# A change to a kernel

A Trainium2 kernel in raw Bass. Each change is traced through the code before it is run; then its result is given, and at the end why.

## The inputs

The reference program's inputs, by name, type and shape:

~~~text
x: float32 [8, 1024, 128]
adj: int32 [1024, 1024]
L0_gnn_Wq: float32 [128, 128]
L0_gnn_bq: float32 [128]
L0_gnn_Wk: float32 [128, 128]
L0_gnn_bk: float32 [128]
L0_gnn_Wv: float32 [128, 128]
L0_gnn_bv: float32 [128]
L0_gnn_Wo: float32 [128, 128]
L0_gnn_bo: float32 [128]
L0_gnn_gamma: float32 [128]
L0_gnn_beta: float32 [128]
L0_ffn_Wg: float32 [128, 8]
L0_ffn_bg: float32 [8]
L0_ffn_bias: float32 [8]
L0_ffn_W1: float32 [8, 128, 256]
L0_ffn_b1: float32 [8, 256]
L0_ffn_W2: float32 [8, 256, 128]
L0_ffn_b2: float32 [8, 128]
~~~

## The kernel

This version passes the check below. Parts that the changes do not touch are left out, as marked.

~~~python
from contextlib import ExitStack
import numpy as np
import concourse.bass as bass
from concourse import mybir
F32 = mybir.dt.float32
F32R = mybir.dt.float32r
BF16 = mybir.dt.bfloat16
I32 = mybir.dt.int32
ALU = mybir.AluOpType
ACT = mybir.ActivationFunctionType
AX = mybir.AxisListType
P = 128
B, N, D = 8, 1024, 128
H = 4
DH = D // H
TB = N // P
TILES = B * TB
QC = 512
NQ = N // QC
G = NQ * TB
E, HID = 8, 256
HC = HID // P
CH = B * N // QC
TC = QC // P
EPS = 1e-5
LOW = float(np.exp(np.float32(-10.0)))
HIGH = float(np.exp(np.float32(10.0)))
QK_PIECES = ((0, 0), (1, 0), (1, 1), (0, 1))
EXP_LN_SET = "natural_log_exp_and_others"
SCALE = float(DH) ** -0.5
STACK_DMAS = 2 * H * 4
STQ_DMAS = H * 4
ADDS = G - NQ
def adds_to(g):
    return g - g // TB
def build(nc, t):
    ctx = ExitStack()
    with ctx:
        def sb(name, shape, dt=F32, where=ctx):
            return where.enter_context(nc.sbuf_tensor(name, shape, dt))
        def sem(name):
            return ctx.enter_context(nc.semaphore(name))
        ident = sb("ident", [P, P])
        identb = sb("identb", [P, P], BF16)
        ones = sb("ones", [P, P])
        xall = sb("xall", [P, TILES, D])
        neghalf = sb("neghalf", [P, TILES])
# ... lines 48 to 50 left out
        wg = sb("wg", [P, E])
        gbias = sb("gbias", [P, E])
        gbias2 = sb("gbias2", [P, E])
        att = ExitStack()
        stack = [[sb(f"stack_{n}{i}", [P, H, N], F32R, att) for n in "qk"] for i in range(2)]
        bound = sb("bound", [P, TB, N], F32, att)
        probs = [sb(f"probs{i}", [P, H, QC], F32, att) for i in range(2)]
        xn = sb("xn", [P, TB, D], F32, att)
        xnb = [sb(f"xnb{i}", [P, TB, D], F32, att) for i in range(2)]
        xT = sb("xT", [P, N], F32, att)
        parts = [[sb(f"part_{n}{s}", [P, N], F32R, att) for s in ("hi", "lo")] for n in "qk"]
# ... lines 62 to 82 left out
        x2T = sb("x2T", [P, CH, QC])
        x2s = sb("x2s", [P, 2, QC])
        x2 = sb("x2", [P, 2, TC, D])
        w1 = sb("w1", [P, E, HID])
        w2 = sb("w2", [P, E, HC, D])
        b1 = sb("b1", [P, E, HC])
        b2 = sb("b2", [1, E, D])
        hid = [sb(f"hid{i}", [P, HC, QC]) for i in range(2)]
        st3 = sb("st3", [P, 2, TC, 6])
        mv3 = sb("mv3", [P, 2, TC, 2])
        rstd3 = sb("rstd3", [P, 2, TC])
        shift3 = sb("shift3", [P, 2, TC])
        logit = sb("logit", [P, TILES, E])
        rank8 = sb("rank8", [P, E])
        eq = sb("eq", [P, TILES, E])
        one1 = sb("one1", [P, TILES, E])
        one2 = sb("one2", [P, TILES, E])
        top = sb("top", [P, 7, TILES])
        comb = sb("comb", [P, TILES, E])
        sc = [ctx.enter_context(nc.psum_tensor(f"scores{i}", [P, 2, QC], F32)) for i in range(2)]
        pctx = [ctx.enter_context(nc.psum_tensor(f"pctx{i}", [P, QC], F32)) for i in range(2)]
        pden = ctx.enter_context(nc.psum_tensor("pden", [P, QC], F32))
        misc = ctx.enter_context(nc.psum_tensor("misc", [P, QC], F32))
        mask_banks = [sc[i][:, k, :].bitcast(BF16) for i in range(2) for k in range(2)]
        s_x0, s_x, s_adj, s_w, s_fw = (sem(f"s_{n}_loaded") for n in ("x0", "x", "adj", "w", "fw"))
        s_stk = [sem(f"s_stack{i}") for i in range(2)]
        s_stq = [sem(f"s_stack_q_end{i}") for i in range(2)]
# ... lines 110 to 113 left out
        s_st1, s_r1, s_xn, s_xb = sem("s_stats1"), sem("s_rstd1"), sem("s_xn"), sem("s_xn_bo")
# ... lines 115 to 117 left out
        s_V, s_Ve = sem("s_v"), sem("s_v_copied")
        s_S, s_e, s_p, s_U = sem("s_scores"), sem("s_exp"), sem("s_probs"), sem("s_pctx")
        s_den, s_ln, s_R, s_pc, s_add = (sem(f"s_{n}") for n in ("pden", "lnden", "rden", "part_ctx", "ctxs"))
        s_O, s_res = sem("s_oproj"), sem("s_res")
        s_st2, s_r2, s_ln2, s_x1 = sem("s_stats2"), sem("s_rstd2"), sem("s_ln2"), sem("s_x1")
        s_c1, s_c2 = sem("s_aggr1"), sem("s_aggr2")
        s_c3, s_st3, s_r3, s_x2 = sem("s_aggr3"), sem("s_stats3"), sem("s_rstd3"), sem("s_x2")
        s_lg, s_k, s_r8, s_dst = sem("s_logits"), sem("s_top2_steps"), sem("s_rank8"), sem("s_phase2")
        s_x2T, s_x2Te, s_g, s_gd = sem("s_x2T"), sem("s_x2T_copied"), sem("s_gates"), sem("s_comb")
        s_d, s_d2 = sem("s_dlogit"), sem("s_edlogit")
        s_up, s_h, s_y, s_acc, s_o = (sem(f"s_{n}") for n in ("up", "hidden", "y", "acc", "out"))
        block = ctx.enter_context(nc.Block())
        def batches(eng, batch):
            batch(0, 0, 0)
            with eng.Fori(0, (B - 2) // 2) as i:
                batch(i * 2 + 1, i, 1)
                batch(i * 2 + 2, i + 1, 0)
            batch(B - 1, (B - 1) // 2, 1)
        first = lambda b: isinstance(b, int) and b == 0
        last = lambda b: isinstance(b, int) and b == B - 1
        def wait_apart(eng, semaphore, count):
            eng.wait_ge(semaphore, count)
            if not isinstance(count, int):
                eng.nop(nofuse=True)
        def chunks(eng, chunk):
            chunk(0, 0)
            chunk(1, 1)
            with eng.Fori(1, CH // 2) as i:
                chunk(i * 2, 0)
                chunk(i * 2 + 1, 1)
        @block.sync
        def _(sp):
# ... lines 150 to 171 left out
            def batch(b, half, par):
                if not last(b):
                    stacks(b + 1, half + (1 if par else 0), 1 - par)
            stacks(0, 0, 0)
            batches(sp, batch)
            sp.wait_ge(s_U, B * G)
            sp.wait_ge(s_x1, B * NQ)
            sp.wait_ge(s_res, B * NQ)
            sp.dma_start(w1[:, :, :], t["L0_ffn_W1"].rearrange("e d f -> d e f")).then_inc(s_fw, 16)
            sp.dma_start(w2[:, :, :, :], t["L0_ffn_W2"].rearrange("e (c p) d -> p e c d", p=P)).then_inc(s_fw, 16)
            sp.dma_start(b1[:, :, :], t["L0_ffn_b1"].rearrange("e (c p) -> p e c", p=P),
                         allow_slow_non_contiguous=True).then_inc(s_fw, 16)
            sp.dma_start(b2[:, :, :], t["L0_ffn_b2"].rearrange("(a e) d -> a e d", a=1)).then_inc(s_fw, 16)
            sp.dma_start(wg[:, :], t["L0_ffn_Wg"]).then_inc(s_fw, 16)
            sp.dma_start(gbias[:, :], t["L0_ffn_bg"].partition_broadcast(P)).then_inc(s_fw, 16)
            sp.dma_start(gbias2[:, :], t["L0_ffn_bias"].partition_broadcast(P)).then_inc(s_fw, 16)
            ov = t["out"].rearrange("b (n p) d -> p (b n) d", p=P)
            with sp.Fori(0, CH) as c:
                sp.wait_ge(s_acc, (c + 1) * (E * TC))
# ... lines 191 to 193 left out
        def _(pool):
# ... lines 195 to 253 left out
            def batch(b, half, par):
# ... lines 255 to 272 left out
            pool.wait_ge(s_x0, 16)
# ... lines 274 to 286 left out
            def norm3(c, j):
                pool.wait_ge(s_st3, c + 1)
                pool.tensor_tensor(rstd3[:, j, :], mv3[:, j, :, 1], neghalf[:, 0:TC], ALU.pow).then_inc(s_r3, 1)
                pool.wait_ge(s_r3, c * 2 + 1)
                pool.tensor_tensor(shift3[:, j, :], mv3[:, j, :, 0], rstd3[:, j, :], ALU.mult).then_inc(s_r3, 1)
            chunks(pool, norm3)
        @block.tensor
        def _(pe):
# ... lines 295 to 422 left out
            pe.wait_ge(s_fw, 7 * 16)
            def gates(c, j):
                pe.wait_ge(s_x2, c + 1)
                if not (isinstance(c, int) and c < 2):
                    pe.wait_ge(s_x2Te, c * 2 - 2)
                for n in range(TC):
                    q = pe.transpose(sc[j][:, 0, P * n:P * (n + 1)], x2[:, j, n, :], ident[:, :])
                q.then_inc(s_x2T, 1)
                pe.wait_ge(s_x2Te, c * 2 + 2)
                if not (isinstance(c, int) and c < 2):
                    pe.wait_ge(s_lg, c - 1)
                for n in range(TC):
                    q = pe.matmul(pctx[j][:, E * n:E * (n + 1)], x2s[:, j, P * n:P * (n + 1)], wg[:, :],
                                  start=True, stop=True)
                q.then_inc(s_g, 1)
            chunks(pe, gates)
            pe.wait_ge(s_gd, 1)
            def experts(c):
                for e in range(E + 1):
                    if e < E:
                        if not (isinstance(c, int) and e < 2):
                            pe.wait_ge(s_h, c * (E * HC) + max(e - 1, 0) * HC)
                        for k in range(HC):
                            q = pe.matmul(sc[e % 2][:, k, :], w1[:, e, P * k:P * (k + 1)],
                                          x2T[:, bass.ds(c, 1), :], start=True, stop=True)
                        q.then_inc(s_up, 1)
                    if e > 0:
                        f = e - 1
                        y, hd = pctx[f % 2], hid[f % 2]
                        pe.wait_ge(s_h, c * (E * HC) + e * HC)
                        if not (isinstance(c, int) and f < 2):
                            pe.wait_ge(s_acc, c * (E * TC) + max(f - 1, 0) * TC)
                        for n in range(TC):
                            for k in range(HC):
                                pe.matmul(y[:, P * n:P * (n + 1)], hd[:, k, P * n:P * (n + 1)],
                                          w2[:, f, k, :], start=(k == 0), stop=False)
                            q = pe.matmul(y[:, P * n:P * (n + 1)], ones[0:1, 0:P], b2[0:1, f, :],
                                          start=False, stop=True)
                        q.then_inc(s_y, 1)
            experts(0)
            with pe.Fori(1, CH) as c:
                experts(c)
        @block.scalar
        def _(act):
# ... lines 467 to 534 left out
            act.wait_ge(s_fw, 7 * 16)
            def evacuate(c, j):
                act.wait_ge(s_x2T, c + 1)
                if not (isinstance(c, int) and c < 2):
                    act.wait_ge(s_g, c - 1)
                act.activation(x2s[:, j, :], sc[j][:, 0, :], ACT.Copy).then_inc(s_x2Te, 1)
                act.activation(x2T[:, bass.ds(c, 1), :], sc[j][:, 0, :], ACT.Copy).then_inc(s_x2Te, 1)
                act.wait_ge(s_g, c + 1)
                act.activation(logit[:, bass.ds(c * TC, TC), :],
                               pctx[j][:, 0:TC * E].rearrange("p (n e) -> p n e", n=TC), ACT.Copy).then_inc(s_lg, 1)
            chunks(act, evacuate)
            act.wait_ge(s_d, 1)
            act.activation(top[:, 5, :], top[:, 4, :], ACT.Exp).then_inc(s_d2, 1)
            def relu(c):
                for e in range(E):
                    act.wait_ge(s_up, c * E + e + 1)
                    if not (isinstance(c, int) and e < 2):
                        act.wait_ge(s_y, c * E + max(e - 1, 0))
                    for k in range(HC):
                        act.activation(hid[e % 2][:, k, :], sc[e % 2][:, k, :], ACT.Relu,
                                       bias=b1[:, e, k:k + 1]).then_inc(s_h, 1)
            relu(0)
            with act.Fori(1, CH) as c:
                relu(c)
        @block.vector
        def _(dve):
# ... lines 561 to 574 left out
            def fixup(mv, done):
                dve.tensor_scalar(mv[:, :, 0], mv[:, :, 0], -1.0, None, ALU.mult)
                dve.tensor_scalar(mv[:, :, 1], mv[:, :, 1], EPS, None, ALU.add).then_inc(done, 1)
# ... lines 578 to 670 left out
            dve.wait_ge(s_x1, B * NQ)
            dve.wait_ge(s_fw, 7 * 16)
            def norm3(c, j):
                dve.wait_ge(s_r3, c * 2 + 2)
                if not (isinstance(c, int) and c < 2):
                    dve.wait_ge(s_x2T, c - 1)
                for n in range(TC):
                    q = dve.tensor_scalar(x2[:, j, n, :], xall[:, bass.ds(c * TC + n, 1), :], rstd3[:, j, n:n + 1],
                                          shift3[:, j, n:n + 1], ALU.mult, ALU.add)
                q.then_inc(s_x2, 1)
            def stats3(c, j):
                for n in range(TC):
                    q = dve.bn_stats(st3[:, j, n, :], xall[:, bass.ds(c * TC + n, 1), :])
                q.then_inc(s_c3, 1)
                wait_apart(dve, s_c3, c * 2 + 1)
                for n in range(TC):
                    q = dve.bn_aggr(mv3[:, j, n, :], st3[:, j, n, :])
                q.then_inc(s_c3, 1)
                dve.wait_ge(s_c3, c * 2 + 2)
                fixup(mv3[:, j, :, :], s_st3)
            def chunk3(c, j):
                stats3(c, j)
                if not (isinstance(c, int) and c == 0):
                    norm3(c - 1, 1 - j)
            chunks(dve, chunk3)
            norm3(CH - 1, 1)
            steps = [0]
            def step(q):
                steps[0] += 1
                q.then_inc(s_k, 1)
                dve.wait_ge(s_k, steps[0])
            def per_expert(ap):
                return ap.unsqueeze(2).to_broadcast([P, TILES, E])
            def per_tile(ap):
                return ap.unsqueeze(1).to_broadcast([P, TILES, E])
            for e in range(E):
                q = dve.memset(rank8[:, e:e + 1], float(E - e))
            dve.wait_ge(s_lg, CH)
            step(dve.tensor_tensor(logit[:, :, :], logit[:, :, :], per_tile(gbias[:, :]), ALU.add))
            step(dve.tensor_tensor(logit[:, :, :], logit[:, :, :], per_tile(gbias2[:, :]), ALU.add))
            for best, (value, rank, one) in enumerate(((0, 2, one1), (1, 3, one2))):
                step(dve.tensor_reduce(top[:, value, :], logit[:, :, :], axis=AX.X, op=ALU.max))
                step(dve.tensor_tensor(eq[:, :, :], logit[:, :, :], per_expert(top[:, value, :]), ALU.is_equal))
                step(dve.tensor_tensor(eq[:, :, :], eq[:, :, :], per_tile(rank8[:, :]), ALU.mult))
                step(dve.tensor_reduce(top[:, rank, :], eq[:, :, :], axis=AX.X, op=ALU.max))
                step(dve.tensor_tensor(one[:, :, :], per_tile(rank8[:, :]), per_expert(top[:, rank, :]), ALU.is_equal))
                if best == 0:
                    step(dve.scalar_tensor_tensor(out=logit[:, :, :], in0=one1[:, :, :], scalar=-3e38,
                                                  in1=logit[:, :, :], op0=ALU.mult, op1=ALU.add))
            dve.tensor_tensor(top[:, 4, :], top[:, 1, :], top[:, 0, :], ALU.subtract).then_inc(s_d, 1)
            dve.wait_ge(s_d2, 1)
            step(dve.tensor_scalar(top[:, 6, :], top[:, 5, :], 1.0, None, ALU.add))
            step(dve.reciprocal(top[:, 6, :], top[:, 6, :]))
            step(dve.tensor_tensor(top[:, 5, :], top[:, 5, :], top[:, 6, :], ALU.mult))
            step(dve.tensor_tensor(one1[:, :, :], one1[:, :, :], per_expert(top[:, 6, :]), ALU.mult))
            step(dve.tensor_tensor(one2[:, :, :], one2[:, :, :], per_expert(top[:, 5, :]), ALU.mult))
            dve.tensor_tensor(comb[:, :, :], one1[:, :, :], one2[:, :, :], ALU.add).then_inc(s_gd, 1)
            dve.wait_ge(s_gd, 1)
            with dve.Fori(0, CH) as c:
                for e in range(E):
                    dve.wait_ge(s_y, c * E + e + 1)
                    for n in range(TC):
                        if e:
                            dve.wait_ge(s_acc, c * (E * TC) + (e - 1) * TC + n + 1)
                        tile = xall[:, bass.ds(c * TC + n, 1), :]
                        dve.scalar_tensor_tensor(out=tile, in0=pctx[e % 2][:, P * n:P * (n + 1)],
                                                 scalar=comb[:, bass.ds(c * TC + n, 1), e], in1=tile,
                                                 op0=ALU.mult, op1=ALU.add).then_inc(s_acc, 1)
INPUTS = ["x", "adj"] + [f"L0_gnn_{n}" for n in ("Wq", "bq", "Wk", "bk", "Wv", "bv", "Wo", "bo", "gamma", "beta")] \
    + [f"L0_ffn_{n}" for n in ("Wg", "bg", "bias", "W1", "b1", "W2", "b2")]
def kernel(**inputs):
# ... lines 742 to 745 left out
    for name in INPUTS:
        a = np.ascontiguousarray(inputs[name])
        arrays[f"in_{name}"] = a
        tensors[name] = nc.dram_tensor(f"in_{name}", a.shape, mybir.dt.from_np(a.dtype), kind="ExternalInput").ap()
    tensors["out"] = nc.dram_tensor("out_dram", (B, N, D), F32, kind="ExternalOutput").ap()
# ... lines 751 to 754 left out
~~~

## The check

Each version is built for the chip and then run in the instruction-level simulator with its race detector on. The run must end, and the outputs must be finite and agree with the reference within bounds. A version can fail by a data race, a semaphore race, a deadlock, NaN or inf, wrong values, a read of memory that it has not written, or a refusal by the build. The simulator fills memory that was never written with NaN and refuses most reads of bytes that still belong to an earlier tile.

## Change 1, to the kernel above

~~~diff
--- before.py
+++ after.py
@@ -29,7 +29,10 @@
 EXP_LN_SET = "natural_log_exp_and_others"
 SCALE = float(DH) ** -0.5
 STACK_DMAS = 2 * H * 4
+FW_DMAS = 8
 STQ_DMAS = H * 4
+BEFORE_EXP = 13
+TOP_STEPS = 20
 ADDS = G - NQ
 def adds_to(g):
     return g - g // TB
@@ -51,14 +54,16 @@
         wg = sb("wg", [P, E])
         gbias = sb("gbias", [P, E])
         gbias2 = sb("gbias2", [P, E])
+        b1 = sb("b1", [P, E, HC])
         att = ExitStack()
-        stack = [[sb(f"stack_{n}{i}", [P, H, N], F32R, att) for n in "qk"] for i in range(2)]
+        stack = [[sb(f"stack_{n}{i}", [P, H, N], F32R, att) for n in "qk"] for i in range(1)]
+        parts = [[sb(f"part_{n}{s}", [P, N], F32R, att) for s in ("hi", "lo")] for n in "qk"]
+        xn = sb("xn", [P, TB, D], F32, att)
+        xT = sb("xT", [P, N], F32, att)
+        stack += [[sb(f"stack_{n}1", [P, H, N], F32R, att) for n in "qk"]]
         bound = sb("bound", [P, TB, N], F32, att)
         probs = [sb(f"probs{i}", [P, H, QC], F32, att) for i in range(2)]
-        xn = sb("xn", [P, TB, D], F32, att)
         xnb = [sb(f"xnb{i}", [P, TB, D], F32, att) for i in range(2)]
-        xT = sb("xT", [P, N], F32, att)
-        parts = [[sb(f"part_{n}{s}", [P, N], F32R, att) for s in ("hi", "lo")] for n in "qk"]
         v = [sb(f"v{i}", [P, TB, D], F32, att) for i in range(2)]
         lnden = sb("lnden", [P, QC], F32, att)
         rden = [sb(f"rden{i}", [P, QC], F32, att) for i in range(2)]
@@ -80,25 +85,36 @@
         adj_in = bound[:, :, :].bitcast(I32)
         adj01 = [p[:, :, :].bitcast(BF16) for p in probs]
         att.close()
-        x2T = sb("x2T", [P, CH, QC])
-        x2s = sb("x2s", [P, 2, QC])
-        x2 = sb("x2", [P, 2, TC, D])
-        w1 = sb("w1", [P, E, HID])
-        w2 = sb("w2", [P, E, HC, D])
-        b1 = sb("b1", [P, E, HC])
-        b2 = sb("b2", [1, E, D])
-        hid = [sb(f"hid{i}", [P, HC, QC]) for i in range(2)]
-        st3 = sb("st3", [P, 2, TC, 6])
-        mv3 = sb("mv3", [P, 2, TC, 2])
-        rstd3 = sb("rstd3", [P, 2, TC])
-        shift3 = sb("shift3", [P, 2, TC])
-        logit = sb("logit", [P, TILES, E])
+        w1 = [sb(f"w1_{part}", [P, E, HC, P], F32R) for part in ("hi", "lo")]
+        w2 = [sb(f"w2_{part}", [P, E, HC, D], F32R) for part in ("hi", "lo")]
+        b2 = [sb(f"b2_{part}", [2 * E, D], F32R) for part in ("hi", "lo")]
+        pick = sb("pick", [2 * E, E, P], F32R)
+        raw = ExitStack()
+        w1_raw = sb("w1_raw", [P, E, HC, P], F32, raw)
+        w2_raw = sb("w2_raw", [P, E, HC, D], F32, raw)
+        b2_raw = sb("b2_raw", [2 * E, D], F32, raw)
+        raw.close()
+        x2 = sb("x2", [P, TC, D])
+        x2s = sb("x2s", [P, QC])
+        x2p = [[sb(f"x2_{part}{i}", [P, QC], F32R) for part in ("hi", "lo")] for i in range(2)]
+        st3 = sb("st3", [P, TC, 6])
+        mv3 = sb("mv3", [P, TC, 2])
+        rstd3 = sb("rstd3", [P, TC])
+        shift3 = sb("shift3", [P, TC])
+        logit = sb("logit", [P, TC, E])
         rank8 = sb("rank8", [P, E])
-        eq = sb("eq", [P, TILES, E])
-        one1 = sb("one1", [P, TILES, E])
-        one2 = sb("one2", [P, TILES, E])
-        top = sb("top", [P, 7, TILES])
-        comb = sb("comb", [P, TILES, E])
+        eq = sb("eq", [P, TC, E])
+        one1 = sb("one1", [P, TC, E])
+        one2 = sb("one2", [P, TC, E])
+        top = sb("top", [P, 7, TC])
+        comb = sb("comb", [P, TC, E])
+        comb2 = sb("comb2", [P, TC, 2 * E])
+        combT = [sb(f"combT{i}", [2 * E, QC], F32R) for i in range(2)]
+        ysb = sb("ysb", [P, QC])
+        pick_raw = sb("pick_raw", [2 * E, E, P])
+        act_r = [sb(f"relu{i}", [P, HC, QC]) for i in range(2)]
+        act_m = [sb(f"weighted{i}", [P, HC, QC]) for i in range(2)]
+        hid = [[sb(f"hid_{part}{i}", [P, HC, QC], F32R) for part in ("hi", "lo")] for i in range(2)]
         sc = [ctx.enter_context(nc.psum_tensor(f"scores{i}", [P, 2, QC], F32)) for i in range(2)]
         pctx = [ctx.enter_context(nc.psum_tensor(f"pctx{i}", [P, QC], F32)) for i in range(2)]
         pden = ctx.enter_context(nc.psum_tensor("pden", [P, QC], F32))
@@ -121,30 +137,33 @@
         s_O, s_res = sem("s_oproj"), sem("s_res")
         s_st2, s_r2, s_ln2, s_x1 = sem("s_stats2"), sem("s_rstd2"), sem("s_ln2"), sem("s_x1")
         s_c1, s_c2 = sem("s_aggr1"), sem("s_aggr2")
+        s_pick, s_r8 = sem("s_pick"), sem("s_rank8")
+        s_wp = sem("s_weight_parts")
         s_c3, s_st3, s_r3, s_x2 = sem("s_aggr3"), sem("s_stats3"), sem("s_rstd3"), sem("s_x2")
-        s_lg, s_k, s_r8, s_dst = sem("s_logits"), sem("s_top2_steps"), sem("s_rank8"), sem("s_phase2")
-        s_x2T, s_x2Te, s_g, s_gd = sem("s_x2T"), sem("s_x2T_copied"), sem("s_gates"), sem("s_comb")
-        s_d, s_d2 = sem("s_dlogit"), sem("s_edlogit")
-        s_up, s_h, s_y, s_acc, s_o = (sem(f"s_{n}") for n in ("up", "hidden", "y", "acc", "out"))
+        s_x2T, s_x2s, s_x2h, s_x2l = (sem(f"s_{n}") for n in ("x2T", "x2T_copied", "x2_upper", "x2_parts"))
+        s_g, s_lg, s_top, s_d2, s_gd = (sem(f"s_{n}") for n in ("gates", "logits", "top2", "edlogit", "comb"))
+        s_cTT, s_cT, s_cb = sem("s_combT"), sem("s_combT_copied"), sem("s_weight_spread")
+        s_up, s_relu, s_m, s_hh = (sem(f"s_{n}") for n in ("up", "relu", "weighted", "hidden_upper"))
+        s_hl = [sem(f"s_hidden_lower{k}") for k in range(HC)]
+        s_dn, s_ye, s_oT, s_oa, s_o = (sem(f"s_{n}") for n in ("down", "y_copied", "y_turned", "y_added", "out"))
         block = ctx.enter_context(nc.Block())
+        def in_pairs(eng, count, body):
+            body(0, 0, 0)
+            with eng.Fori(0, (count - 2) // 2) as i:
+                body(i * 2 + 1, i, 1)
+                body(i * 2 + 2, i + 1, 0)
+            body(count - 1, (count - 1) // 2, 1)
         def batches(eng, batch):
-            batch(0, 0, 0)
-            with eng.Fori(0, (B - 2) // 2) as i:
-                batch(i * 2 + 1, i, 1)
-                batch(i * 2 + 2, i + 1, 0)
-            batch(B - 1, (B - 1) // 2, 1)
+            in_pairs(eng, B, batch)
+        def chunks(eng, chunk):
+            in_pairs(eng, CH, chunk)
         first = lambda b: isinstance(b, int) and b == 0
         last = lambda b: isinstance(b, int) and b == B - 1
         def wait_apart(eng, semaphore, count):
             eng.wait_ge(semaphore, count)
             if not isinstance(count, int):
                 eng.nop(nofuse=True)
-        def chunks(eng, chunk):
-            chunk(0, 0)
-            chunk(1, 1)
-            with eng.Fori(1, CH // 2) as i:
-                chunk(i * 2, 0)
-                chunk(i * 2 + 1, 1)
+        at_end = lambda c: isinstance(c, int) and c == CH - 1
         @block.sync
         def _(sp):
             xv = t["x"].rearrange("b (n p) d -> p (b n) d", p=P)
@@ -172,22 +191,25 @@
             def batch(b, half, par):
                 if not last(b):
                     stacks(b + 1, half + (1 if par else 0), 1 - par)
+                    return
+                for done, dmas in ((s_stk, STACK_DMAS), (s_stq, STQ_DMAS)):
+                    sp.wait_ge(done[par], B // 2 * (16 * dmas))
+                sp.dma_start(w1_raw[:, :, :, :].rearrange("p e c d -> p e (c d)"),
+                             t["L0_ffn_W1"].rearrange("e d f -> d e f")).then_inc(s_fw, 16)
+                sp.dma_start(w2_raw[:, :, :, :],
+                             t["L0_ffn_W2"].rearrange("e (c p) d -> p e c d", p=P)).then_inc(s_fw, 16)
+                for k in range(2):
+                    sp.dma_start(b2_raw[E * k:E * (k + 1), :], t["L0_ffn_b2"]).then_inc(s_fw, 16)
+                sp.dma_start(b1[:, :, :], t["L0_ffn_b1"].rearrange("e (c p) -> p e c", p=P),
+                             allow_slow_non_contiguous=True).then_inc(s_fw, 16)
+                sp.dma_start(wg[:, :], t["L0_ffn_Wg"]).then_inc(s_fw, 16)
+                sp.dma_start(gbias[:, :], t["L0_ffn_bg"].partition_broadcast(P)).then_inc(s_fw, 16)
+                sp.dma_start(gbias2[:, :], t["L0_ffn_bias"].partition_broadcast(P)).then_inc(s_fw, 16)
             stacks(0, 0, 0)
             batches(sp, batch)
-            sp.wait_ge(s_U, B * G)
-            sp.wait_ge(s_x1, B * NQ)
-            sp.wait_ge(s_res, B * NQ)
-            sp.dma_start(w1[:, :, :], t["L0_ffn_W1"].rearrange("e d f -> d e f")).then_inc(s_fw, 16)
-            sp.dma_start(w2[:, :, :, :], t["L0_ffn_W2"].rearrange("e (c p) d -> p e c d", p=P)).then_inc(s_fw, 16)
-            sp.dma_start(b1[:, :, :], t["L0_ffn_b1"].rearrange("e (c p) -> p e c", p=P),
-                         allow_slow_non_contiguous=True).then_inc(s_fw, 16)
-            sp.dma_start(b2[:, :, :], t["L0_ffn_b2"].rearrange("(a e) d -> a e d", a=1)).then_inc(s_fw, 16)
-            sp.dma_start(wg[:, :], t["L0_ffn_Wg"]).then_inc(s_fw, 16)
-            sp.dma_start(gbias[:, :], t["L0_ffn_bg"].partition_broadcast(P)).then_inc(s_fw, 16)
-            sp.dma_start(gbias2[:, :], t["L0_ffn_bias"].partition_broadcast(P)).then_inc(s_fw, 16)
             ov = t["out"].rearrange("b (n p) d -> p (b n) d", p=P)
             with sp.Fori(0, CH) as c:
-                sp.wait_ge(s_acc, (c + 1) * (E * TC))
+                sp.wait_ge(s_oa, c + 1)
                 sp.dma_start(ov[:, bass.ts(c, TC), :], xall[:, bass.ts(c, TC), :]).then_inc(s_o, 16)
             sp.wait_ge(s_o, CH * 16)
         @block.gpsimd
@@ -251,6 +273,17 @@
                     pool.wait_ge(s_add, b * ADDS + adds_to(g) - 1)
                 pool.tensor_tensor(ctxs[g // TB][:, :], ctxs[g // TB][:, :], part_ctx[(adds_to(g) - 1) % 2][:, :],
                                    ALU.add).then_inc(s_add, 1)
+            def into_parts(raw, parts, n):
+                upper, lower = parts
+                pool.tensor_scalar(upper, raw, 1.0, 0.0, ALU.mult, ALU.add).then_inc(s_wp, 1)
+                pool.wait_ge(s_wp, 2 * n + 1)
+                pool.tensor_tensor(lower, raw, upper.bitcast(F32), ALU.subtract).then_inc(s_wp, 1)
+            def weight_parts(n):
+                if n == 0:
+                    pool.wait_ge(s_fw, FW_DMAS * 16)
+                experts = slice(2 * (n % 4), 2 * (n % 4) + 2)
+                raw, w = ((w1_raw, w1), (w2_raw, w2))[n // 4]
+                into_parts(raw[:, experts, :, :], [part[:, experts, :, :] for part in w], n)
             def batch(b, half, par):
                 for g in range(G):
                     if g == 2 and not last(b):
@@ -270,6 +303,8 @@
                             xn_bias(b + 1, 1 - par)
                     if not first(b) and g in (10, 12, 13, 14):
                         norm2(b - 1, 1, (10, 12, 13, 14).index(g))
+                    if last(b) and g >= TB:
+                        weight_parts(g - TB)
             pool.wait_ge(s_x0, 16)
             pool.wait_ge(s_w, 160)
             rstd1_of(0)
@@ -284,12 +319,55 @@
             for qc in range(NQ):
                 for n in range(4):
                     norm2(B - 1, qc, n)
-            def norm3(c, j):
-                pool.wait_ge(s_st3, c + 1)
-                pool.tensor_tensor(rstd3[:, j, :], mv3[:, j, :, 1], neghalf[:, 0:TC], ALU.pow).then_inc(s_r3, 1)
-                pool.wait_ge(s_r3, c * 2 + 1)
-                pool.tensor_tensor(shift3[:, j, :], mv3[:, j, :, 0], rstd3[:, j, :], ALU.mult).then_inc(s_r3, 1)
-            chunks(pool, norm3)
+            into_parts(b2_raw[:, :], [part[:, :] for part in b2], TB)
+            pool.wait_ge(s_U, B * G)
+            pool.wait_ge(s_res, B * NQ)
+            pool.memset(pick_raw[:, :, :], 0.0).then_inc(s_pick, 1)
+            for k in range(2):
+                pool.wait_ge(s_pick, k + 1)
+                pool.affine_select(out=pick_raw[:, :, :], in_=pick_raw[:, :, :], compare_op=ALU.not_equal, fill=1.0,
+                                   base=-E * k, pattern=[[-1, E], [0, P]], channel_multiplier=1).then_inc(s_pick, 1)
+            pool.wait_ge(s_pick, 3)
+            pool.tensor_scalar(pick[:, :, :], pick_raw[:, :, :], 1.0, 0.0, ALU.mult, ALU.add).then_inc(s_pick, 1)
+            def norm3(p):
+                pool.wait_ge(s_st3, p + 1)
+                if not first(p):
+                    pool.wait_ge(s_x2, p)
+                pool.tensor_tensor(rstd3[:, :], mv3[:, :, 1], neghalf[:, 0:TC], ALU.pow).then_inc(s_r3, 1)
+                pool.wait_ge(s_r3, p * 2 + 1)
+                pool.tensor_tensor(shift3[:, :], mv3[:, :, 0], rstd3[:, :], ALU.mult).then_inc(s_r3, 1)
+            def x2_parts(p, j, lower):
+                if not lower:
+                    wait_apart(pool, s_x2s, p + 1)
+                    if not (isinstance(p, int) and p < 2):
+                        wait_apart(pool, s_up, p * E - E)
+                    pool.tensor_scalar(x2p[j][0][:, :], x2s[:, :], 1.0, 0.0, ALU.mult, ALU.add).then_inc(s_x2h, 1)
+                else:
+                    wait_apart(pool, s_x2h, p + 1)
+                    pool.tensor_tensor(x2p[j][1][:, :], x2s[:, :], x2p[j][0][:, :].bitcast(F32), ALU.subtract)\
+                        .then_inc(s_x2l, 1)
+            def lower_hidden(c, e):
+                pool.wait_ge(s_hh, c * (E * HC) + HC * e + 1)
+                if not (first(c) and e < 2):
+                    pool.wait_ge(s_dn, c * E + e - 1)
+                pool.tensor_tensor(hid[e % 2][1][:, 0, :], act_m[e % 2][:, 0, :], hid[e % 2][0][:, 0, :].bitcast(F32),
+                                   ALU.subtract).then_inc(s_hl[0], 1)
+            def chunk(c, half, par):
+                for e in range(E):
+                    if e >= 1:
+                        lower_hidden(c, e - 1)
+                    elif not first(c):
+                        lower_hidden(c - 1, E - 1)
+                    if not at_end(c):
+                        if e == 0:
+                            norm3(c + 1)
+                        if e in (3, 4):
+                            x2_parts(c + 1, 1 - par, e - 3)
+            norm3(0)
+            for k in range(2):
+                x2_parts(0, 0, k)
+            chunks(pool, chunk)
+            lower_hidden(CH - 1, E - 1)
         @block.tensor
         def _(pe):
             pe.wait_ge(s_w, 160)
@@ -420,48 +498,97 @@
             sums(B - 1, G - 1)
             context(B - 1, 1, G - 1)
             oproj(B - 1, 1, False)
-            pe.wait_ge(s_fw, 7 * 16)
-            def gates(c, j):
-                pe.wait_ge(s_x2, c + 1)
-                if not (isinstance(c, int) and c < 2):
-                    pe.wait_ge(s_x2Te, c * 2 - 2)
+            def turn_x2(p):
+                pe.wait_ge(s_x2, p + 1)
+                if first(p):
+                    pe.wait_ge(s_res, B * NQ)
+                else:
+                    pe.wait_ge(s_cT, p)
                 for n in range(TC):
-                    q = pe.transpose(sc[j][:, 0, P * n:P * (n + 1)], x2[:, j, n, :], ident[:, :])
+                    q = pe.transpose(misc[:, P * n:P * (n + 1)], x2[:, n, :], ident[:, :])
                 q.then_inc(s_x2T, 1)
-                pe.wait_ge(s_x2Te, c * 2 + 2)
-                if not (isinstance(c, int) and c < 2):
-                    pe.wait_ge(s_lg, c - 1)
+            def gates(p):
+                pe.wait_ge(s_x2s, p + 1)
                 for n in range(TC):
-                    q = pe.matmul(pctx[j][:, E * n:E * (n + 1)], x2s[:, j, P * n:P * (n + 1)], wg[:, :],
+                    q = pe.matmul(misc[:, E * n:E * (n + 1)], x2s[:, P * n:P * (n + 1)], wg[:, :],
                                   start=True, stop=True)
                 q.then_inc(s_g, 1)
-            chunks(pe, gates)
-            pe.wait_ge(s_gd, 1)
-            def experts(c):
-                for e in range(E + 1):
-                    if e < E:
-                        if not (isinstance(c, int) and e < 2):
-                            pe.wait_ge(s_h, c * (E * HC) + max(e - 1, 0) * HC)
-                        for k in range(HC):
-                            q = pe.matmul(sc[e % 2][:, k, :], w1[:, e, P * k:P * (k + 1)],
-                                          x2T[:, bass.ds(c, 1), :], start=True, stop=True)
-                        q.then_inc(s_up, 1)
-                    if e > 0:
-                        f = e - 1
-                        y, hd = pctx[f % 2], hid[f % 2]
-                        pe.wait_ge(s_h, c * (E * HC) + e * HC)
-                        if not (isinstance(c, int) and f < 2):
-                            pe.wait_ge(s_acc, c * (E * TC) + max(f - 1, 0) * TC)
-                        for n in range(TC):
-                            for k in range(HC):
-                                pe.matmul(y[:, P * n:P * (n + 1)], hd[:, k, P * n:P * (n + 1)],
-                                          w2[:, f, k, :], start=(k == 0), stop=False)
-                            q = pe.matmul(y[:, P * n:P * (n + 1)], ones[0:1, 0:P], b2[0:1, f, :],
-                                          start=False, stop=True)
-                        q.then_inc(s_y, 1)
-            experts(0)
-            with pe.Fori(1, CH) as c:
-                experts(c)
+            def turn_comb(p):
+                pe.wait_ge(s_gd, p + 1)
+                if not (isinstance(p, int) and p < 2):
+                    pe.wait_ge(s_oa, p - 1)
+                for n in range(TC):
+                    q = pe.transpose(misc[0:2 * E, P * n:P * (n + 1)], comb2[:, n, :], ident[:, :])
+                q.then_inc(s_cTT, 1)
+            def turn_y(c, p):
+                pe.wait_ge(s_ye, c + 1)
+                if p is not None:
+                    pe.wait_ge(s_lg, p + 1)
+                else:
+                    pe.wait_ge(s_cT, CH)
+                for n in range(TC):
+                    q = pe.transpose(misc[:, P * n:P * (n + 1)], ysb[:, P * n:P * (n + 1)], ident[:, :])
+                q.then_inc(s_oT, 1)
+            def up(c, par, e):
+                if e == 0:
+                    pe.wait_ge(s_x2l, c + 1)
+                if not (first(c) and e < 2):
+                    pe.wait_ge(s_relu, c * (E * HC) + HC * (e - 1))
+                hi, lo = x2p[par]
+                for k in range(HC):
+                    for n, (w, x) in enumerate(((0, hi), (0, lo), (1, hi))):
+                        q = pe.matmul(sc[e % 2][:, k, :], w1[w][:, e, k, :], x[:, :], start=(n == 0), stop=(n == 2))
+                q.then_inc(s_up, 1)
+            def spread_weight(c, par, e):
+                if e == 0:
+                    pe.wait_ge(s_cT, c + 1)
+                if not (first(c) and e < 2):
+                    pe.wait_ge(s_m, c * (E * HC) + HC * (e - 1))
+                pe.matmul(pctx[e % 2][:, :], pick[:, e, :], combT[par][:, :], start=True, stop=True).then_inc(s_cb, 1)
+            def down(c, par, e):
+                if e == 0:
+                    if not first(c):
+                        pe.wait_ge(s_ye, c)
+                    for part in b2:
+                        pe.matmul(pden[:, :], part[:, :], combT[par][:, :], start=(part is b2[0]), stop=False)
+                hi, lo = hid[e % 2]
+                pe.wait_ge(s_hh, c * (E * HC) + HC * (e + 1))
+                for w in range(2):
+                    for k in range(HC):
+                        pe.matmul(pden[:, :], w2[w][:, e, k, :], hi[:, k, :], start=False, stop=False)
+                for k in range(HC):
+                    pe.wait_ge(s_hl[k], c * E + e + 1)
+                    q = pe.matmul(pden[:, :], w2[0][:, e, k, :], lo[:, k, :], start=False,
+                                  stop=(e == E - 1 and k == HC - 1))
+                q.then_inc(s_dn, 1)
+            def chunk(c, half, par):
+                for e in range(E):
+                    up(c, par, e)
+                    spread_weight(c, par, e)
+                    if e >= 2:
+                        down(c, par, e - 2)
+                    elif not first(c):
+                        down(c - 1, 1 - par, E - 2 + e)
+                    if not at_end(c):
+                        if e == 2:
+                            turn_x2(c + 1)
+                        if e == 3:
+                            gates(c + 1)
+                    if e == 4 and not first(c):
+                        turn_y(c - 1, None if at_end(c) else c + 1)
+                    if e == 6 and not at_end(c):
+                        turn_comb(c + 1)
+            pe.wait_ge(s_fw, FW_DMAS * 16)
+            turn_x2(0)
+            gates(0)
+            turn_comb(0)
+            pe.wait_ge(s_wp, 18)
+            pe.wait_ge(s_pick, 4)
+            chunks(pe, chunk)
+            down(CH - 1, 1, E - 2)
+            down(CH - 1, 1, E - 1)
+            pe.wait_ge(s_oa, CH - 1)
+            turn_y(CH - 1, None)
         @block.scalar
         def _(act):
             def norm(p, k):
@@ -532,30 +659,60 @@
                 vcopy(0, 0, c)
             batches(act, batch)
             one_over_sums(B - 1, G - 1)
-            act.wait_ge(s_fw, 7 * 16)
-            def evacuate(c, j):
-                act.wait_ge(s_x2T, c + 1)
-                if not (isinstance(c, int) and c < 2):
-                    act.wait_ge(s_g, c - 1)
-                act.activation(x2s[:, j, :], sc[j][:, 0, :], ACT.Copy).then_inc(s_x2Te, 1)
-                act.activation(x2T[:, bass.ds(c, 1), :], sc[j][:, 0, :], ACT.Copy).then_inc(s_x2Te, 1)
-                act.wait_ge(s_g, c + 1)
-                act.activation(logit[:, bass.ds(c * TC, TC), :],
-                               pctx[j][:, 0:TC * E].rearrange("p (n e) -> p n e", n=TC), ACT.Copy).then_inc(s_lg, 1)
-            chunks(act, evacuate)
-            act.wait_ge(s_d, 1)
-            act.activation(top[:, 5, :], top[:, 4, :], ACT.Exp).then_inc(s_d2, 1)
-            def relu(c):
+            def copy_x2(p):
+                act.wait_ge(s_x2T, p + 1)
+                if not first(p):
+                    act.wait_ge(s_g, p)
+                    act.wait_ge(s_x2l, p)
+                act.activation(x2s[:, :], misc[:, :], ACT.Copy).then_inc(s_x2s, 1)
+            def exp_difference(p):
+                act.wait_ge(s_top, p * TOP_STEPS + BEFORE_EXP)
+                act.activation(top[:, 5, :], top[:, 4, :], ACT.Exp).then_inc(s_d2, 1)
+            def copy_comb(p, j):
+                act.wait_ge(s_cTT, p + 1)
+                if not (isinstance(p, int) and p < 2):
+                    act.wait_ge(s_cb, p * E - E)
+                act.activation(combT[j][:, :], misc[0:2 * E, :], ACT.Copy).then_inc(s_cT, 1)
+            def copy_y(c):
+                act.wait_ge(s_dn, c * E + E)
+                if not first(c):
+                    act.wait_ge(s_oT, c)
+                act.activation(ysb[:, :], pden[:, :], ACT.Copy).then_inc(s_ye, 1)
+            def relu(c, e):
+                act.wait_ge(s_up, c * E + e + 1)
+                if not (first(c) and e < 2):
+                    act.wait_ge(s_m, c * (E * HC) + HC * (e - 1))
+                for k in range(HC):
+                    act.activation(act_r[e % 2][:, k, :], sc[e % 2][:, k, :], ACT.Relu,
+                                   bias=b1[:, e, k:k + 1]).then_inc(s_relu, 1)
+            def upper_hidden(c, e):
+                if not (first(c) and e < 2):
+                    act.wait_ge(s_dn, c * E + e - 1)
+                for k in range(HC):
+                    act.wait_ge(s_m, c * (E * HC) + HC * e + k + 1)
+                    act.activation(hid[e % 2][0][:, k, :], act_m[e % 2][:, k, :], ACT.Copy).then_inc(s_hh, 1)
+            def chunk(c, half, par):
                 for e in range(E):
-                    act.wait_ge(s_up, c * E + e + 1)
-                    if not (isinstance(c, int) and e < 2):
-                        act.wait_ge(s_y, c * E + max(e - 1, 0))
-                    for k in range(HC):
-                        act.activation(hid[e % 2][:, k, :], sc[e % 2][:, k, :], ACT.Relu,
-                                       bias=b1[:, e, k:k + 1]).then_inc(s_h, 1)
-            relu(0)
-            with act.Fori(1, CH) as c:
-                relu(c)
+                    if e == 2 and not first(c):
+                        copy_y(c - 1)
+                    if not at_end(c):
+                        if e == 3:
+                            copy_x2(c + 1)
+                        if e == 5:
+                            exp_difference(c + 1)
+                        if e == 7:
+                            copy_comb(c + 1, 1 - par)
+                    relu(c, e)
+                    if e >= 1:
+                        upper_hidden(c, e - 1)
+                    elif not first(c):
+                        upper_hidden(c - 1, E - 1)
+            copy_x2(0)
+            exp_difference(0)
+            copy_comb(0, 0)
+            chunks(act, chunk)
+            upper_hidden(CH - 1, E - 1)
+            copy_y(CH - 1)
         @block.vector
         def _(dve):
             def stats1(p, half):
@@ -668,74 +825,120 @@
             residual(B - 1, 1, 1)
             stats2(B - 1, 1, 0)
             stats2(B - 1, 1, 1)
+            def stats3(p):
+                if not first(p):
+                    dve.wait_ge(s_r3, p * 2)
+                for n in range(TC):
+                    q = dve.bn_stats(st3[:, n, :], xall[:, bass.ds(p * TC + n, 1), :])
+                q.then_inc(s_c3, 1)
+                wait_apart(dve, s_c3, p * 2 + 1)
+                for n in range(TC):
+                    q = dve.bn_aggr(mv3[:, n, :], st3[:, n, :])
+                q.then_inc(s_c3, 1)
+                dve.wait_ge(s_c3, p * 2 + 2)
+                fixup(mv3[:, :, :], s_st3)
+            def norm3(p):
+                dve.wait_ge(s_r3, p * 2 + 2)
+                if not first(p):
+                    dve.wait_ge(s_x2T, p)
+                for n in range(TC):
+                    q = dve.tensor_scalar(x2[:, n, :], xall[:, bass.ds(p * TC + n, 1), :], rstd3[:, n:n + 1],
+                                          shift3[:, n:n + 1], ALU.mult, ALU.add)
+                q.then_inc(s_x2, 1)
+            def per_expert(ap):
+                return ap.unsqueeze(2).to_broadcast([P, TC, E])
+            def per_tile(ap):
+                return ap.unsqueeze(1).to_broadcast([P, TC, E])
+            def top2(p, part):
+                done = [0 if part == 0 else BEFORE_EXP]
+                def step(q):
+                    done[0] += 1
+                    q.then_inc(s_top, 1)
+                    dve.wait_ge(s_top, p * TOP_STEPS + done[0])
+                if part == 0:
+                    dve.wait_ge(s_g, p + 1)
+                    if not first(p):
+                        dve.wait_ge(s_top, p * TOP_STEPS)
+                    dve.tensor_tensor(logit[:, :, :], misc[:, 0:TC * E].rearrange("p (n e) -> p n e", n=TC),
+                                      per_tile(gbias[:, :]), ALU.add).then_inc(s_lg, 1)
+                    dve.wait_ge(s_lg, p + 1)
+                    step(dve.tensor_tensor(logit[:, :, :], logit[:, :, :], per_tile(gbias2[:, :]), ALU.add))
+                    for best, (value, rank, one) in enumerate(((0, 2, one1), (1, 3, one2))):
+                        step(dve.tensor_reduce(top[:, value, :], logit[:, :, :], axis=AX.X, op=ALU.max))
+                        step(dve.tensor_tensor(eq[:, :, :], logit[:, :, :], per_expert(top[:, value, :]), ALU.is_equal))
+                        step(dve.tensor_tensor(eq[:, :, :], eq[:, :, :], per_tile(rank8[:, :]), ALU.mult))
+                        step(dve.tensor_reduce(top[:, rank, :], eq[:, :, :], axis=AX.X, op=ALU.max))
+                        step(dve.tensor_tensor(one[:, :, :], per_tile(rank8[:, :]), per_expert(top[:, rank, :]),
+                                               ALU.is_equal))
+                        if best == 0:
+                            step(dve.scalar_tensor_tensor(out=logit[:, :, :], in0=one1[:, :, :], scalar=-3e38,
+                                                          in1=logit[:, :, :], op0=ALU.mult, op1=ALU.add))
+                    step(dve.tensor_tensor(top[:, 4, :], top[:, 1, :], top[:, 0, :], ALU.subtract))
+                    assert done[0] == BEFORE_EXP
+                    return
+                dve.wait_ge(s_d2, p + 1)
+                if not first(p):
+                    dve.wait_ge(s_cTT, p)
+                step(dve.tensor_scalar(top[:, 6, :], top[:, 5, :], 1.0, None, ALU.add))
+                step(dve.reciprocal(top[:, 6, :], top[:, 6, :]))
+                step(dve.tensor_tensor(top[:, 5, :], top[:, 5, :], top[:, 6, :], ALU.mult))
+                step(dve.tensor_tensor(one1[:, :, :], one1[:, :, :], per_expert(top[:, 6, :]), ALU.mult))
+                step(dve.tensor_tensor(one2[:, :, :], one2[:, :, :], per_expert(top[:, 5, :]), ALU.mult))
+                step(dve.tensor_tensor(comb[:, :, :], one1[:, :, :], one2[:, :, :], ALU.add))
+                step(dve.tensor_scalar(comb2[:, :, 0:E].bitcast(F32R), comb[:, :, :], 1.0, None, ALU.mult))
+                assert done[0] == TOP_STEPS
+                dve.tensor_tensor(comb2[:, :, E:], comb[:, :, :], comb2[:, :, 0:E], ALU.subtract).then_inc(s_gd, 1)
+            def weighted(c, e):
+                dve.wait_ge(s_cb, c * E + e + 1)
+                if not (first(c) and e < 2):
+                    dve.wait_ge(s_hh, c * (E * HC) + HC * (e - 1))
+                    for k in range(HC):
+                        dve.wait_ge(s_hl[k], c * E + e - 1)
+                for k in range(HC):
+                    dve.wait_ge(s_relu, c * (E * HC) + HC * e + k + 1)
+                    dve.tensor_tensor(act_m[e % 2][:, k, :], act_r[e % 2][:, k, :], pctx[e % 2][:, :], ALU.mult)\
+                        .then_inc(s_m, 1)
+            def lower_hidden(c, e):
+                dve.wait_ge(s_hh, c * (E * HC) + HC * (e + 1))
+                dve.wait_ge(s_m, c * (E * HC) + HC * (e + 1))
+                if not (first(c) and e < 2):
+                    dve.wait_ge(s_dn, c * E + e - 1)
+                dve.tensor_tensor(hid[e % 2][1][:, 1, :], act_m[e % 2][:, 1, :], hid[e % 2][0][:, 1, :].bitcast(F32),
+                                  ALU.subtract).then_inc(s_hl[1], 1)
+            def add_y(c):
+                dve.wait_ge(s_oT, c + 1)
+                tiles = xall[:, bass.ds(c * TC, TC), :]
+                dve.tensor_tensor(tiles, misc[:, :].rearrange("p (n d) -> p n d", n=TC), tiles, ALU.add)\
+                    .then_inc(s_oa, 1)
+            def chunk(c, half, par):
+                for e in range(E):
+                    weighted(c, e)
+                    if e >= 1:
+                        lower_hidden(c, e - 1)
+                    elif not first(c):
+                        lower_hidden(c - 1, E - 1)
+                    if not at_end(c):
+                        if e == 0:
+                            stats3(c + 1)
+                        if e == 1:
+                            norm3(c + 1)
+                        if e in (4, 5):
+                            top2(c + 1, e - 4)
+                    if e == 5 and not first(c):
+                        add_y(c - 1)
             dve.wait_ge(s_x1, B * NQ)
-            dve.wait_ge(s_fw, 7 * 16)
-            def norm3(c, j):
-                dve.wait_ge(s_r3, c * 2 + 2)
-                if not (isinstance(c, int) and c < 2):
-                    dve.wait_ge(s_x2T, c - 1)
-                for n in range(TC):
-                    q = dve.tensor_scalar(x2[:, j, n, :], xall[:, bass.ds(c * TC + n, 1), :], rstd3[:, j, n:n + 1],
-                                          shift3[:, j, n:n + 1], ALU.mult, ALU.add)
-                q.then_inc(s_x2, 1)
-            def stats3(c, j):
-                for n in range(TC):
-                    q = dve.bn_stats(st3[:, j, n, :], xall[:, bass.ds(c * TC + n, 1), :])
-                q.then_inc(s_c3, 1)
-                wait_apart(dve, s_c3, c * 2 + 1)
-                for n in range(TC):
-                    q = dve.bn_aggr(mv3[:, j, n, :], st3[:, j, n, :])
-                q.then_inc(s_c3, 1)
-                dve.wait_ge(s_c3, c * 2 + 2)
-                fixup(mv3[:, j, :, :], s_st3)
-            def chunk3(c, j):
-                stats3(c, j)
-                if not (isinstance(c, int) and c == 0):
-                    norm3(c - 1, 1 - j)
-            chunks(dve, chunk3)
-            norm3(CH - 1, 1)
-            steps = [0]
-            def step(q):
-                steps[0] += 1
-                q.then_inc(s_k, 1)
-                dve.wait_ge(s_k, steps[0])
-            def per_expert(ap):
-                return ap.unsqueeze(2).to_broadcast([P, TILES, E])
-            def per_tile(ap):
-                return ap.unsqueeze(1).to_broadcast([P, TILES, E])
+            dve.wait_ge(s_fw, FW_DMAS * 16)
             for e in range(E):
                 q = dve.memset(rank8[:, e:e + 1], float(E - e))
-            dve.wait_ge(s_lg, CH)
-            step(dve.tensor_tensor(logit[:, :, :], logit[:, :, :], per_tile(gbias[:, :]), ALU.add))
-            step(dve.tensor_tensor(logit[:, :, :], logit[:, :, :], per_tile(gbias2[:, :]), ALU.add))
-            for best, (value, rank, one) in enumerate(((0, 2, one1), (1, 3, one2))):
-                step(dve.tensor_reduce(top[:, value, :], logit[:, :, :], axis=AX.X, op=ALU.max))
-                step(dve.tensor_tensor(eq[:, :, :], logit[:, :, :], per_expert(top[:, value, :]), ALU.is_equal))
-                step(dve.tensor_tensor(eq[:, :, :], eq[:, :, :], per_tile(rank8[:, :]), ALU.mult))
-                step(dve.tensor_reduce(top[:, rank, :], eq[:, :, :], axis=AX.X, op=ALU.max))
-                step(dve.tensor_tensor(one[:, :, :], per_tile(rank8[:, :]), per_expert(top[:, rank, :]), ALU.is_equal))
-                if best == 0:
-                    step(dve.scalar_tensor_tensor(out=logit[:, :, :], in0=one1[:, :, :], scalar=-3e38,
-                                                  in1=logit[:, :, :], op0=ALU.mult, op1=ALU.add))
-            dve.tensor_tensor(top[:, 4, :], top[:, 1, :], top[:, 0, :], ALU.subtract).then_inc(s_d, 1)
-            dve.wait_ge(s_d2, 1)
-            step(dve.tensor_scalar(top[:, 6, :], top[:, 5, :], 1.0, None, ALU.add))
-            step(dve.reciprocal(top[:, 6, :], top[:, 6, :]))
-            step(dve.tensor_tensor(top[:, 5, :], top[:, 5, :], top[:, 6, :], ALU.mult))
-            step(dve.tensor_tensor(one1[:, :, :], one1[:, :, :], per_expert(top[:, 6, :]), ALU.mult))
-            step(dve.tensor_tensor(one2[:, :, :], one2[:, :, :], per_expert(top[:, 5, :]), ALU.mult))
-            dve.tensor_tensor(comb[:, :, :], one1[:, :, :], one2[:, :, :], ALU.add).then_inc(s_gd, 1)
-            dve.wait_ge(s_gd, 1)
-            with dve.Fori(0, CH) as c:
-                for e in range(E):
-                    dve.wait_ge(s_y, c * E + e + 1)
-                    for n in range(TC):
-                        if e:
-                            dve.wait_ge(s_acc, c * (E * TC) + (e - 1) * TC + n + 1)
-                        tile = xall[:, bass.ds(c * TC + n, 1), :]
-                        dve.scalar_tensor_tensor(out=tile, in0=pctx[e % 2][:, P * n:P * (n + 1)],
-                                                 scalar=comb[:, bass.ds(c * TC + n, 1), e], in1=tile,
-                                                 op0=ALU.mult, op1=ALU.add).then_inc(s_acc, 1)
+            q.then_inc(s_r8, 1)
+            dve.wait_ge(s_r8, 1)
+            stats3(0)
+            norm3(0)
+            top2(0, 0)
+            top2(0, 1)
+            chunks(dve, chunk)
+            lower_hidden(CH - 1, E - 1)
+            add_y(CH - 1)
 INPUTS = ["x", "adj"] + [f"L0_gnn_{n}" for n in ("Wq", "bq", "Wk", "bk", "Wv", "bv", "Wo", "bo", "gamma", "beta")] \
     + [f"L0_ffn_{n}" for n in ("Wg", "bg", "bias", "W1", "b1", "W2", "b2")]
 def kernel(**inputs):
~~~

### Trace

1. Hunks in order.
- Constants: `FW_DMAS = 8`, `BEFORE_EXP = 13`, `TOP_STEPS = 20`.
- SBUF, attention part: `b1` moves before `att`; the order becomes stack 0, parts, xn, xT, stack 1, bound, probs, xnb.
- SBUF, expert part: `w1`, `w2`, `b2`, `pick` and the raw copies, then buffers laid over the raws after `raw.close()`.
- Semaphores: new names; `in_pairs` replaces the old `chunks`.
- sync: weight loads move into the last batch; the output waits on `s_oa`.
- gpsimd: `weight_parts` in the last batch, then `pick`, `norm3`, `x2_parts`, `lower_hidden`.
- tensor: `misc` is shared by four users, `pden` accumulates y, `pctx` holds spread weights, `sc` holds up.
- scalar and vector: matching copies, `top2`, `weighted`, `lower_hidden`, `add_y`.

2. Is the early weight load laid over live attention data? Per partition, stack 0 is 2 x 4 x 1024 x 4 = 32768 bytes, parts 4 x 4096 = 16384, xn 4096, xT 4096: 57344 bytes before stack 1. From the same base, w1 is 2 x 8192, w2 is 2 x 8192, b2 is 2 x 512, pick is 4096: 37888. The raws follow: 8192 + 8192 + 512 = 16896, ending at 54784. So the raws lie in parts, xn and the start of xT, and the w parts lie in stack 0 plus 5120 bytes of parts.

3. The last batch is 7, with par 1, so it uses stack 1; stack 0 belongs to batch 6. sp waits `done[par]` with par 1: s_stk[1] and s_stq[1] reach 4 x 16 x DMAs, which means the stacking DMAs of batch 7 have landed. Those DMAs read parts, so parts are free. parts derive from projections of xT, and xT from xn, so these are finished for batch 7 unless V's projection also reads xT or xn later. `vproj` is left out; raws end at 54784, and xT starts at 57344 - 4096 = 53248, so b2_raw and the tail of w2_raw cover xT's first 1536 bytes. Exactly: w1_raw is 37888 to 46080, w2_raw 46080 to 54272, b2_raw 54272 to 54784. The vproj read order is not printed, so it is not guessed at.

4. weight_parts(0) runs at g = 8 of batch 7 on gpsimd, writing w1 into stack 0. Were batch 6's score matmuls finished? The wait `s_fw >= 128` covers eight DMAs: w1, w2, two b2, b1, wg, gbias, gbias2. Eight. Those follow the stacks of batch 7, and gpsimd at g = 8 has already passed per-group waits of batch 7 (`s_add`, for instance; the calls are in lines left out), which follow batch 6's scores on TensorE, whose matmuls complete in order. The w parts reach 32768 in w1 and w2 exactly, and b2 and pick lie in 32768 to 37888, in parts. Closed by that order.

5. Counts of s_wp: n = 0 to 7 plus b2 at n = TB = 8, two each, 18; PE waits 18. The upper wait is `2 * n + 1`. G = 16, so g - TB is 0 to 7. `w1[:, experts]` is [P, 2, HC, P], legal. Is the next raw read ordered? The raws are only read. Closed.

6. Now the buffers laid over the raws: x2 (2048), x2s (2048), x2p (8192) begin at 37888, and reach 50176; st3 96 x 4 = 384 bytes and on. vector `stats3(0)` writes st3, at 50176, inside w2_raw (46080 to 54272). vector reaches it after `s_x1 >= B * NQ` and `s_fw`. Then norm3(0) writes x2, over w1_raw. Who holds these back until `weight_parts` has read the raws? s_x1 is raised by the last norm2-side work; gpsimd performs norm2(7) after its loop, and the residual chain. If s_x1 is raised by gpsimd's norm2 of batch 7, then all weight_parts precede it in the queue, and s_x1 follows.

7. Then b2's split, `into_parts(b2_raw...)`, comes after the norm2 loop, so s_x1 does not cover it. b2_raw is 54272 to 54784 on partitions 0 to 15. Which buffers lie there? Continue from 50176: st3 TC x 6 x 4 = 96, to 50272; mv3 32, 50304; rstd3 16 and shift3 16, to 50336 (with rounding to 32, 50368); logit 128, rank8 32, eq 128, one1 128, one2 128, top 112 (or 128), comb 128, comb2 256: about 51424. combT 2 x 2048: to 55520. combT0 is 51424 to 53472, combT1 53472 to 55520. combT1 covers b2_raw; it is first written by copy_comb(1), far behind. Is it ordered? PE waits `s_wp >= 18` before chunks, and copy_comb(1) follows s_cTT of turn_comb(1), inside chunks. Closed.

8. ysb follows at 55520, pick_raw [16, 8, 128] 4096 at 57568, act_r, act_m 4096 each x2 and hid 16384: these lie in stack 1 and, past 57344 + 32768 = 90112, in bound. pick_raw 57568 to 61664 lies in stack 1. gpsimd's `pool.wait_ge(s_U, B * G)` covers the last scores, and s_res the last oproj. act_r begins at 61664, act_m ends at 78048, hid at 94432, touching bound. Writers follow PE's chunk, after s_pick 4. Closed. The scalar write of combT0 lies in w2_raw: 51424 to 53472, ordered through s_cTT after s_gd after vector's s_x1. xnb and v lie after bound.

9. Rank8's write by vector at its start: inside w2_raw; s_x1 precedes. Does s_x1 follow gpsimd's norm2? norm2 is gpsimd's, left out in part; the x1 count B * NQ, once per half, fits. gpsimd's memset wait on s_res follows s_U.

10. Semaphore waits: gpsimd norm3(0) waits s_st3 1; rstd3 to s_r3 1, shift3 to 2. fixup has two vector instructions, increment only on the second: in0 column 0 and column 1 differ; the first completes in order on a FIFO engine, as in the passing code's shape. norm3(1) waits s_x2 >= 1. stats3(1) waits s_r3 2 before rewriting mv3. Its bn_stats writes st3, last read by bn_aggr, covered by s_c3 2.

11. top2(0): 1 step for gbias2, then best 0 gives 6, best 1 gives 5, then subtract: 13. Part 2 gives 7 more: 20. comb2 upper is written with `.bitcast(F32R)` and read as F32; comb2's second half reads it after its step. Before p = 1, part 1 waits s_cTT 1 before rewriting comb. comb2's reader at the transpose is covered; comb's own reader is vector's s_gd increment, implied by s_cTT. logit at p: waits s_top 20p. top[5] by scalar Exp of p+1 follows s_top (p+1)*20 + 13, after the previous vector reads. combT transposes into misc rows 0:16 in F32; comb2 upper is rounded, so copying to F32R is a rounding of both; lower is small. Fine.

12. misc order per chunk c at PE: turn_x2(c+1) at e = 2, gates at 3, turn_y(c-1) at 4, turn_comb(c+1) at 6. turn_x2(p) waits s_cT p, so copy_comb(p-1) has read. gates wait s_x2s. turn_y waits s_lg p+1. turn_comb waits s_gd and s_oa p-1: for p = c+1, oa c, so add_y(c-1) done. For p = 1, no y yet; misc reader logit is covered by s_gd. Chunk 1: turn_comb(2) waits oa 1: add_y(0). Last chunk 15: turn_y(14) waits s_cT 16; turn_y(15) waits s_oa 15. Closed.

13. Deadlock probe, chunk 1. PE at e = 4: up(4) needs s_relu of e = 2, then spread, down(2) needs hh of e = 2, that is upper_hidden(2), which scalar runs at e = 3 after copy_x2(c+1) and relu(3). copy_x2 needs s_x2T from PE e = 2, after down(0), which needs hh at e = 0 (scalar e = 1) and s_hl of e = 0 (gpsimd e = 1, vector e = 1). norm3(c+1) on vector at e = 1 needs gpsimd norm3 at e = 0, needing stats3 at vector e = 0. gpsimd norm3 sits after lower_hidden(c-1, 7), which needs hh. Fine. copy_y(c-1) at scalar e = 2 needs s_dn c*8, from PE e = 1's down. PE down(c, 0) at e = 2 waits s_ye c: copy_y, before relu(2), whose up(2) was issued earlier. Fine.

14. top2 part 0 at vector e = 4, after lower_hidden(3), needs s_g from PE e = 3, needing copy_x2 at scalar e = 3 before relu(3). PE up(3) needs only relu(1). Fine. exp at scalar e = 5 needs top2 part 0 at vector e = 4, needing lower_hidden(3), hh from scalar e = 4. Fine. copy_comb at scalar e = 7 needs PE e = 6's turn_comb, needing s_gd at vector e = 5: weighted(5) needs relu(5), after exp. add_y(c-1) at vector e = 5, needs s_oT from PE e = 4, needing s_lg from vector e = 4. Fine. turn_comb follows down(4): hh of e = 4 by scalar e = 5. Fine. gpsimd x2_parts at e = 3 waits s_x2s, after lower_hidden(2). Fine; at p >= 2 waits s_up p*8-8, that is chunk p-2 done. Fine.

15. Race on x2s: copy_x2(p) waits s_g p and s_x2l p. Race on act_m: weighted(e) waits hh and both s_hl of e-2. act_r: relu waits s_m. sc bank: up waits s_relu; PE count c*16 + 2(e-1) covers e-2. pctx waits s_m. hid lower: waits s_dn c*8+e-1. hid upper likewise, and its subtractors are covered by s_dn through s_hl. pden: down(0) starts with `start=True` on the first b2 and `stop` at e = 7; it waits s_ye. combT[par] reader b2 matmuls of chunk c occur at e = 2 of chunk c; copy_comb(c+2) waits s_cb p*8-8 = (c+1)*8, meaning the spreads of chunk c are done. Spread 7 follows down(0) of chunk c in PE order. Closed.

16. First use of pden and pctx by PE: pden's last attention reader is scalar's lnden, before PE's last `oproj`. pctx[0] and [1] last readers: spread waits come after s_pick 4, which follows s_U and s_res. sc follows exps, read by s_p-chained groups. Closed.

17. gpsimd's `lower_hidden` reads only SBUF. The wait on hh alone, `c*16+2e+1`, covers upper k = 0; act_m is implied by s_m through scalar's own wait. vector's `add_y` has one PSUM input. Register loads: `at_end` and `first` are constants only at the peeled ends; `p = c+1` inside chunk 14 is 15, and in_pairs gives 14 loop chunks, 7 trips. `(first(p))` for p = 1 from the integer chunk 0: not first, and p < 2 applies. From the loop, c = 1 gives p = 2 onwards. Closed.

18. Does the race detector see unordered output? sp waits s_oa c+1; add_y is one instruction. xall reads by stats3(c+1) touch other tiles. Space: hid ends at 94432 from the base, below attention's own top.

19. No fault is established. The riskiest access is the early load over parts and xT, closed for parts by `sp.wait_ge(done[par], B // 2 * (16 * dmas))`, with xT resting on left-out vproj lines; next is combT over the raws, closed by the s_x1 and `s_wp` order. The forecast is a pass, with residual doubt on those unseen lines.

Verdict before the run: it passes the check (chance of passing: 66 in 100).

### Result

The version failed with a data race.

~~~text
RaceCondition: Single-core race (core 0)
WRITE(w2_raw) without proper synchronization with prior op READ(xT) which is PE instruction #1554, but this WRITE is only synchronized with PE instructions through #1541. The current op is SDMA packets on HWDGE queue of SP (qSPDynamicHW) engines 0,1,2,3,4,5,6,7,8,9,10,11,12,13,14,15 (#397 on engine 0).
Prior Instruction I-2521 :  PE Matmult wait:S[s_qk_biased]>=R[PE_tmp_2376] out=[dt.float32@misc_set:[[512, 128], [1, 128]]] in=[dt.float32@wT_v_set:[[128, 128], [1, 128]], dt.float32@xT_set:[[1024, 128], [1, 128]]] start_tensor_calc=True stop_tensor_calc=True tile_size=(128, 128) tile_position=(0, 0) 
Current Instruction I-321 :  SP DMACopy out=[dt.float32@w2_raw_set:[[2048, 128], [128, 16], [1, 128]]] in=[dt.float32@in_L0_ffn_W2_set:[[512, 32], [16384, 16], [1, 512]]] queue=qSPDynamicHW mode=Copy oob_is_err=True cce_op=AluOpType.bypass single_packet=False dst_dge_shape=(262144, 4, 512, 16, 1048576, 32, 0, 1) ant_dge_precooked=False  update:S[s_fw_loaded]+=16
~~~

## Trying a fix

The message pairs SP's DMA into `w2_raw` (I-321, queue entry #397) with PE's matmult I-2521, PE instruction #1554, which reads `wT_v` and `xT`. The DMA is ordered only after PE #1541. The change places `w2_raw` at bytes 46080 to 54272, and `xT` begins at 53248. Step 3 found this overlap but left V's reads open. `s_stk` and `s_stq` prove that the query and key parts were stacked; the V projection follows on PE. Laying the raws over `xT` and removing `sp.wait_ge(s_U, B * G)`, `sp.wait_ge(s_x1, B * NQ)` and `sp.wait_ge(s_res, B * NQ)` from before the loads set it off. A repair must wait for batch 7's V matmuls without waiting for its end, since gpsimd needs `s_fw` at g = 8. Group 7's context uses the last of the eight V tiles, so `s_U` at `(B - 1) * G + TB` suffices. `b2_raw` also lies over `xT`; a wait ahead of every load mends both.

~~~diff
--- before.py
+++ after.py
@@ -195,4 +195,5 @@
                 for done, dmas in ((s_stk, STACK_DMAS), (s_stq, STQ_DMAS)):
                     sp.wait_ge(done[par], B // 2 * (16 * dmas))
+                sp.wait_ge(s_U, (B - 1) * G + TB)
                 sp.dma_start(w1_raw[:, :, :, :].rearrange("p e c d -> p e (c d)"),
                              t["L0_ffn_W1"].rearrange("e d f -> d e f")).then_inc(s_fw, 16)
~~~

The count is 7 x 16 + 8 = 120. Eight contexts of batch 7 need every V tile, hence every V projection that reads `xT`, and batch 6's scores are past too. The new risk is a deadlock: gpsimd stops for `s_fw` at g = 8, so group 7's context must not need later gpsimd work; likely it does not. Readers of `xn` on gpsimd and the new expert phase could still hide a second fault, but a pass is likelier. Chance of passing: 72 in 100.

The patched version passed the check.

The run confirms that the added order removes the reported race and brings no deadlock; it was not run on a chip. "Group 7's context uses the last of the eight V tiles" is a guess at left-out lines. The patch orders more than needed: it waits for eight contexts of batch 7, where the race asks only for the V matmuls. It also holds back `b1`, `wg`, `gbias` and `gbias2`, which lie outside the closed region. `w1_raw` lies in `parts` alone, so the wait could perhaps stand after its load; that was not run.

## Why change 1 failed

A write over reused memory must be ordered after every reader of the old bytes. Semaphores that count the q and k stacking DMAs say nothing of V, the other consumer of `xT`. Before the change `sp.wait_ge(s_U, B * G)` stood ahead of the loads. A chip can be harmed: the Trainium skill's "Trainium Architecture — The Big Picture" says engines run in parallel and synchronize only through semaphores, so weights may overwrite `xT` before V is computed.

The trace in hindsight. Step 3 went wrong. It asked whether "V's projection also reads xT or xn later", then dropped the question because `vproj` is left out. Step 19 repeated the doubt and still forecast a pass. The printed wait names only the stacking semaphores; `s_V` and `s_Ve` are separate, and no printed SP line waits on either. The removed block held `sp.wait_ge(s_U, B * G)`, `sp.wait_ge(s_x1, B * NQ)` and `sp.wait_ge(s_res, B * NQ)`, which delayed all loads past attention; no step asked what they ordered. Apart from V's projection, step 3 also counted `xn` as finished through `xT`, though `s_xn_bo` likely points to another consumer of `xn`; the patched version passed with no SP wait that names it.

Other slips: step 4 rests its closure on lines left out. Step 6 first gives `st3` 384 bytes, where it takes 96, as step 7 counts. Step 8 lists `ysb`, 55520 to 57568, among the buffers in stack 1, though all but its last 224 bytes lie on `xT`.

To carry over. When a load is moved earlier over reused memory, list every reader and writer of each buffer under it, and find what orders the load after each, be it a wait on the loading queue or a chain of waits behind one; a wait for one consumer's DMAs does not cover another consumer of the same source unless such a chain leads to it. A removed wait should be asked what it ordered.
